# A change to a kernel

A Trainium2 kernel in raw Bass. Each change is traced through the code before it is run; then its result is given, and at the end why.

## The inputs

The reference program's inputs, by name, type and shape:

~~~text
x: float32 [16, 112, 256]
ctx_1024: float32 [16, 375, 256]
fside_BxSxS2_0: float32 [16, 112, 375]
mask_BxSxS2_ik1: int32 [16, 112, 375]
g_xattn: float32 [1]
g_ffn: float32 [1]
L0_xattn_wq_k: float32 [256, 256]
L0_xattn_wq_b: float32 [256]
L0_xattn_wk_k: float32 [256, 256]
L0_xattn_wk_b: float32 [256]
L0_xattn_wv_k: float32 [256, 256]
L0_xattn_wv_b: float32 [256]
L0_xattn_wo_k: float32 [256, 256]
L0_xattn_wo_b: float32 [256]
L0_ffn_norm_weight: float32 [256]
L0_ffn_router_w: float32 [8, 256]
L0_ffn_sw1: float32 [256, 1024]
L0_ffn_sb1: float32 [1024]
L0_ffn_sw2: float32 [1024, 256]
L0_ffn_sb2: float32 [256]
L0_ffn_ew1: float32 [8, 256, 1024]
L0_ffn_eb1: float32 [8, 1024]
L0_ffn_ew2: float32 [8, 1024, 256]
L0_ffn_eb2: float32 [8, 256]
~~~

## The kernel

This version passes the check below. Parts that the changes do not touch are left out, as marked.

~~~python
from contextlib import ExitStack
import concourse.bass as bass
from concourse import mybir
F32, F16, I32 = mybir.dt.float32, mybir.dt.float16, mybir.dt.int32
ALU = mybir.AluOpType
ACT = mybir.ActivationFunctionType
AX = mybir.AxisListType
P = 128
B, S, D = 16, 112, 256
S2, H = 375, 16
DH = D // H
T = B * S
NT = T // P
NTP = 8
KC = 3
KP = S2 // KC
ND = D // P
E, F = 8, 1024
NF = F // P
TILE = 256
ST = T // TILE
RT = (2 * T + E * (TILE - 1)) // TILE
ZT = -(-(RT + 2) // (B - 2))
ROWS = ZT * (B - 2) * TILE
assert ROWS >= (RT + 2) * TILE
RW = 2 * D + 4
YPAD = 4
YROWS = YPAD + 2 * T
SMALLS = 9
ZEROS = B - 2
QB = 4
QC = B // QB
Q_TILES = [range(-(-c * QB * S // P), -(-(c + 1) * QB * S // P)) for c in range(QC)]
W_ORDER = (1, 0, 2, 3)
HI, LO = 0, 1
PASSES = ((HI, HI), (HI, LO), (LO, HI))
ORDER = [h + d for h in range(0, H, 4) for d in (0, 2, 1, 3)]
SLOT = 64
STACK = 3 * DH
Q_PARTS, K_PARTS = (HI, LO, HI), (HI, HI, LO)
BACK = 2
LN_EPS, RMS_EPS = 1e-5, 1e-8
BIG = 3.0e38
def flamingo_block(nc, x, ctx, gp, mask, g_xattn, g_ffn, wq, bq, wk, bk, wv, bv, wo, bo, nw, router,
# ... lines 45 to 47 left out
    k_scratch = nc.dram_tensor("k_scratch", (B, H, STACK, S2), F16, kind="Internal").ap()
    q_scratch = nc.dram_tensor("q_scratch", (H, STACK, T), F16, kind="Internal").ap()
    x_sent = nc.dram_tensor("x_sent", (ROWS, RW), F16, kind="Internal").ap()
    y_back = nc.dram_tensor("y_back", (YROWS, D), F32, kind="Internal").ap()
    with ExitStack() as st:
        def sb(name, shape, dt):
            return st.enter_context(nc.sbuf_tensor(name, shape, dt))
        def sem(name):
            return st.enter_context(nc.semaphore(name))
# ... lines 57 to 65 left out
        q_stack = arena[:, :].bitcast(F16).rearrange("p (j t) -> p j t", j=H // 2)
        hid32 = arena[:, 0:NF * TILE].rearrange("p (f n) -> p f n", f=NF)
        hid = arena[:, NF * TILE:2 * NF * TILE].bitcast(F16).rearrange("p (a f n) -> p a f n", a=2, f=NF)
        back = arena[:, 0:NT * 2 * D].rearrange("p (i c d) -> p i c d", i=NT, c=2)
        xn2 = arena[:, 0:NT * D].rearrange("p (i d) -> p i d", i=NT)
# ... lines 71 to 111 left out
        before = sb("before", [P, 2, NTP + NT, E], F32)
# ... lines 113 to 115 left out
        est_i = sb("est_i", [P, 2, E], I32)
        tile_of = sb("tile_of", [P, E + 2], I32)
        token_row = sb("token_row", [P, NT], I32)
        words = sb("words", [P, TILE // P, 2], F32)
        dest = sb("dest", [P, TILE // P], I32)
        slots = sb("slots", [P, 2, NT], I32)
        w1s = sb("w1s", [P, ND, F], F32)
# ... lines 123 to 127 left out
        PAD = 2 * DH
# ... lines 129 to 131 left out
        NX = 2 * ND * F // 2 // D
        xin = sb("xin", [P, TILE // P, RW], F16)
        xT = sb("xT", [P, 2 * ND, TILE], F16)
        y_sb = sb("y_sb", [P, TILE // P, D], F32)
        zero = y_sb[:, :, :].rearrange("p a d -> p (a d)").bitcast(F16)
        ps = st.enter_context(nc.psum_tensor("ps", [P, 8, 512], F32))
        SC, PT, OB, PR = (0, 1), (2, 3), (4, 5), (6, 7)
        in_x, in_w = [sem(f"in_x{n}") for n in range(2)], [sem(f"in_wa{n}") for n in range(4)]
        in_small, in_bias = sem("in_small"), sem("in_bias")
        in_ctx = [sem(f"in_ctx{p}") for p in range(2)]
        in_mask = [sem(f"in_mask{p}") for p in range(2)]
        in_gp = [sem(f"in_gp{p}") for p in range(2)]
        consts = sem("consts")
        dve_step, act_step = sem("dve_step"), sem("act_step")
        dve_ask, act_ask, act_gave = sem("dve_ask"), sem("act_ask"), sem("act_gave")
# ... lines 147 to 170 left out
        w1_hi, w1_lo, w2_hi, w2_lo = sem("w1_hi"), sem("w1_lo"), sem("w2_hi"), sem("w2_lo")
        x_in = sem("x_in")
        xT_mm, xT_made = sem("xT_mm"), sem("xT_made")
        h_mm, h_relu, h_hi, h_split = sem("h_mm"), sem("h_relu"), sem("h_hi"), sem("h_split")
        y_mm, y_made, y_out, y_free = sem("y_mm"), sem("y_made"), sem("y_out"), sem("y_free")
        words_taken, word_made, dest_cmp = sem("words_taken"), sem("word_made"), sem("dest_cmp")
        back_in = [sem(f"back_in{n}") for n in range(NT // BACK)]
        mixed, out_done = sem("mixed"), sem("out_done")
        block = st.enter_context(nc.Block())
        SC_FREE, PROBS_FREE, PT_FREE, AT_FREE, O_FREE, Y_FREE = 2, 4, 2, 2, 2, 1
        def bank(n, rows, cols):
            return ps[0:rows, n, 0:cols]
        def turned_ctx(k):
            return ps[:, PR[k], 0:KC * P].bitcast(F16).rearrange("p (a c n) -> p a c n", a=2, c=KC)
        def turned_sums(p):
            return ps[:, OB[p], 256:256 + ND * S].rearrange("p (c q) -> p c q", c=ND)
        @block.sync
        def _(sp):
            half = NT // 2
            w_of = (wq, wk, wv, wo)
            def load_x(n):
                rows = slice(n * half * P, (n + 1) * half * P)
                sp.dma_start(x_sb[:, n * half:(n + 1) * half], x_rows[rows].rearrange("(i p) d -> p i d", p=P)).then_inc(in_x[n], 16)
            def load_attention_weights(n):
                sp.dma_start(wstage[:, n], w_of[n].rearrange("(c p) n -> p c n", p=P)).then_inc(in_w[n], 16)
            def load_context(b, p):
                sp.dma_start(ctx_in[:, p], ctx[bass.ds(b, 1)].rearrange("a (c p) d -> p (a c) d", p=KP)).then_inc(in_ctx[p], 16)
            def load_sides(b, p):
                sp.dma_start(mask_in[:, p], mask[bass.ds(b, 1)].rearrange("a q k -> q (a k)")).then_inc(in_mask[p], 16)
                sp.dma_start(gp_in[:, p], gp[bass.ds(b, 1)].rearrange("a q k -> q (a k)")).then_inc(in_gp[p], 16)
            load_x(0)
            load_context(0, 0)
            load_attention_weights(W_ORDER[0])
            load_x(1)
            for to, of in ((bcol_in[0:2, :], bq), (bcol_in[2:4, :], bk)):
                sp.dma_start(to, of.rearrange("(c p) -> c p", p=P)).then_inc(in_bias, 16)
            load_attention_weights(W_ORDER[1])
            load_sides(0, 0)
            load_attention_weights(W_ORDER[2])
            load_attention_weights(W_ORDER[3])
            smalls = [(bv_in[:, :], bv.rearrange("(a n) -> a n", a=1)),
                      (bo_bc[:, :], bo.partition_broadcast(P)),
                      (nw_bc[:, :], nw.partition_broadcast(P)),
                      (b1_in[0:E], eb1), (b1_in[E:E + 1], sb1.rearrange("(a n) -> a n", a=1)),
                      (r_in[:, :], router),
                      (gates[:, 0:1], g_xattn.partition_broadcast(P)),
                      (gates[:, 1:2], g_ffn.partition_broadcast(P)),
                      (sb2_bc[:, :], sb2.partition_broadcast(P))]
            for to, of in smalls:
                sp.dma_start(to, of).then_inc(in_small, 16)
            load_context(1, 1)
            load_sides(1, 1)
            def restack_keys(b, p):
                for m in range(ND):
                    high, low = sp.compute_val(7 * b + 3 + m), sp.compute_val(2 * b + 1 + m)
                    sp.wait_ge(in_x[0], 16)
                    sp.wait_ge(prep_act, high)
                    sp.wait_ge(prep_lo, low)
                    heads = k_scratch[bass.ds(b, 1), m * H // ND:(m + 1) * H // ND].rearrange("a h r k -> (a h) r k")
                    for n, c in enumerate(K_PARTS):
                        sp.dma_start(heads[:, n * DH:(n + 1) * DH], kT[:, c, m]).then_inc(k_out, 16)
                    sp.wait_ge(k_out, 96 * b + 48 * m + 48)
                    for par in range(2):
                        lo, pairs = par * SLOT, slice(m * H // 2 // ND, (m + 1) * H // 2 // ND)
                        sp.dma_start(kst[lo:lo + STACK, p, pairs], heads.rearrange("(j e) r k -> e r j k", e=2)[par]
                                     ).then_inc(k_in[p][m], 16)
            def load_weights(e):
                if e > 0:
                    sp.wait_ge(w1_lo, e + 1)
                sp.dma_start(w1s[:, :, :], ew1[e].rearrange("(c p) f -> p c f", p=P)).then_inc(in_w1, 16)
                if e > 0:
                    sp.wait_ge(w2_lo, e + 1)
                sp.dma_start(w2s[:, :, :], ew2[e].rearrange("(c p) d -> p c d", p=P)).then_inc(in_w2, 16)
            restack_keys(0, 0)
            sp.wait_ge(gap_zero, 1)
            def restack_queries(c):
                cols = slice(c * QB * S, (c + 1) * QB * S)
                sp.wait_ge(q_hi, ND * (c + 1))
                sp.wait_ge(q_lo, ND * (c + 1))
                for m in range(ND):
                    for n, a in enumerate(Q_PARTS):
                        sp.dma_start(q_scratch[m * H // ND:(m + 1) * H // ND, n * DH:(n + 1) * DH, cols], qT[:, a, m, cols]).then_inc(q_out, 16)
                sp.wait_ge(q_out, 96 * (c + 1))
                for par in range(2):
                    sp.dma_start(q_stack[par * SLOT:par * SLOT + STACK, :, cols],
                                 q_scratch[:, :, cols].rearrange("(j e) r t -> e r j t", e=2)[par]).then_inc(q_in[c], 16)
            restack_queries(0)
            sp.wait_ge(sent_zero, 1)
            def send_zeros(t):
                sp.dma_start(x_sent[bass.ds(t * ZT * TILE, ZT * TILE)].rearrange("(a p) c -> p a c", p=P),
                             zero[:, 0:RW].unsqueeze(1).to_broadcast([P, ZT * TILE // P, RW])).then_inc(z_done, 16)
            def step(t, p, more):
                if more:
                    turned, next_t = sp.compute_val(7 * t + 5), sp.compute_val(t + 1)
                    sp.wait_ge(in_x[0], 16)
                    sp.wait_ge(prep_mm, turned)
                    sp.wait_ge(ctx_lo, next_t)
                    sp.wait_ge(neg_made, next_t)
                    load_context(t + 2, p)
                    load_sides(t + 2, p)
                restack_keys(t + 1, 1 - p)
                if isinstance(t, int) and t + 1 < QC:
                    restack_queries(t + 1)
                if isinstance(t, int) and t + 1 == QC:
                    sp.wait_ge(small_T, 2)
                    sp.dma_start(w1s[:, :, :], sw1.rearrange("(c p) f -> p c f", p=P)).then_inc(in_w1, 16)
                    sp.wait_ge(w_lo, 4)
                    sp.dma_start(w2s[:, :, :], sw2.rearrange("(c p) d -> p c d", p=P)).then_inc(in_w2, 16)
                if more:
                    send_zeros(t)
            for t in range(QC + 1):
                step(t, t % 2, True)
            with sp.Fori(QC // 2, B // 2 - 2) as i:
                step(2 * i + 1, 1, True)
                step(2 * i + 2, 0, True)
            step(B - 3, 1, True)
            step(B - 2, 0, False)
            sp.wait_ge(w1_lo, 1)
            sp.wait_ge(w2_lo, 1)
            load_weights(0)
            sp.wait_ge(av_made, H // 2 * B + AT_FREE)
            sp.dma_start(b2_bc, eb2.partition_broadcast(P)).then_inc(in_b2, 16)
            def load_tile(r):
                sp.dma_start(xin[:, :, :], x_sent[bass.ds(r * TILE, TILE)].rearrange("(a p) c -> p a c", p=P)).then_inc(x_in, 16)
            load_weights(1)
            sp.wait_ge(scattered, 16 * 2 * NT)
            load_tile(0)
            sp.wait_ge(xT_mm, 1)
            sp.wait_ge(words_taken, 1)
            load_tile(1)
            sp.wait_ge(tiles_made, 1)
            for e in range(E):
                first = sp.value_load(tile_of[0:1, e:e + 1], min_val=e, max_val=RT)
                end = sp.value_load(tile_of[0:1, e + 1:e + 2], min_val=e + 1, max_val=RT)
                if e + 2 < E:
                    load_weights(e + 2)
                with sp.Fori(first, end) as r:
                    taken = sp.compute_val(r + 2)
                    sp.wait_ge(in_x[0], 16)
                    sp.wait_ge(xT_mm, taken)
                    sp.wait_ge(words_taken, taken)
                    load_tile(r + 2)
            done = sp.compute_val(end + Y_FREE)
            sp.wait_ge(in_x[0], 16)
            sp.wait_ge(y_free, done)
            for n in range(NT // BACK):
                sp.dma_start(back[:, n * BACK:(n + 1) * BACK].rearrange("p i c d -> p i (c d)"),
                             y_back[YPAD + n * BACK * 2 * P:YPAD + (n + 1) * BACK * 2 * P].rearrange("(i p c) d -> p i (c d)", p=P, c=2)
                             ).then_inc(back_in[n], 16)
            for n in range(NT // BACK):
                sp.wait_ge(mixed, (n + 1) * BACK)
                rows, tiles = slice(n * BACK * P, (n + 1) * BACK * P), slice(n * BACK, (n + 1) * BACK)
                sp.dma_start(out_rows[rows].rearrange("(i p) d -> p i d", p=P), x_sb[:, tiles]).then_inc(out_done, 16)
            sp.wait_ge(out_done, 16 * NT // BACK)
        @block.gpsimd
        def _(pool):
            pool.memset(ident[:, :], 0.0).then_inc(consts, 1)
            pool.wait_ge(consts, 1)
            pool.affine_select(out=ident[:, :], in_=ident[:, :], compare_op=ALU.not_equal, fill=1.0,
                               base=0, pattern=[[-1, P]], channel_multiplier=1).then_inc(consts, 1)
            pool.wait_ge(consts, 2)
            pool.tensor_copy(ident16[:, :], ident[:, :]).then_inc(consts, 1)
            pool.memset(ones16[:, :], 1.0).then_inc(consts, 1)
            pool.wait_ge(consts, 4)
            pool.memset(arena[32:64, :], 0.0).then_inc(gap_zero, 1)
            pool.wait_ge(gap_zero, 1)
            def make_neg(b, p, n):
                loaded = pool.compute_val(16 * n)
                pool.wait_ge(consts, 4)
                pool.wait_ge(in_mask[p], loaded)
                pool.tensor_scalar(neg[:, p], mask_in[:, p], 1.0e9, -1.0e9, ALU.mult, ALU.add).then_inc(neg_made, 1)
            def take_queries(b, p):
                rows = slice(0, SLOT + STACK)
                pool.tensor_copy(qb[rows, p], q_stack[rows, :, bass.ds(b * S, S)]).then_inc(qb_made, 1)
            def split_context(b, p, n, turned):
                loaded = pool.compute_val(16 * n)
                now = pool.compute_val(b + 1)
                pool.wait_ge(consts, 4)
                pool.wait_ge(in_ctx[p], loaded)
                if turned is not None:
                    pool.wait_ge(prep_mm, turned)
                pool.tensor_copy(ctx_pair[:, HI], ctx_in[:, p]).then_inc(ctx_hi, 1)
                pool.wait_ge(consts, 4)
                pool.wait_ge(ctx_hi, now)
                pool.tensor_tensor(ctx_pair[:, LO], ctx_in[:, p], ctx_pair[:, HI], ALU.subtract).then_inc(ctx_lo, 1)
            split_context(0, 0, 1, None)
            make_neg(0, 0, 1)
            for w in (w1, w2):
                pool.memset(w[:, 1].rearrange("p a n c -> p (a n c)").bitcast(F32), 0.0).then_inc(pad_zero, 1)
            split_context(1, 1, 1, ND)
            make_neg(1, 1, 1)
            pool.memset(zero, 0.0).then_inc(sent_zero, 1)
            pool.wait_ge(gap_zero, 1)
            pool.wait_ge(q_in[0], 32)
            take_queries(0, 0)
            take_queries(1, 1)
            pool.memset(tri[:, :], 0.0).then_inc(consts, 1)
            pool.wait_ge(consts, 5)
            pool.affine_select(out=tri[:, :], in_=tri[:, :], compare_op=ALU.is_ge, fill=1.0,
                               base=0, pattern=[[-1, P]], channel_multiplier=1).then_inc(consts, 1)
            for e in range(E):
                pool.memset(order[:, e:e + 1], float(E - e)).then_inc(sum_zero, 1)
            pool.memset(before[:, :, :, :], 0.0).then_inc(sum_zero, 1)
            pool.memset(est[:, :, :], 0.0).then_inc(sum_zero, 1)
            pool.iota(token_row[:, :], [[2 * P, NT]], base=YPAD, channel_multiplier=2).then_inc(sum_zero, 1)
            pool.wait_ge(sum_zero, E + 3)
            def step(t, p, n):
                turned = pool.compute_val(7 * t + 9)
                split_context(t + 2, p, n, turned)
                done = pool.compute_val(16 * t + 16 + SC_FREE)
                pool.wait_ge(consts, 4)
                pool.wait_ge(sc_read, done)
                make_neg(t + 2, p, n)
                take_queries(t + 2, p)
            for t in range(4):
                if t == 2:
                    pool.wait_ge(q_in[1], 32)
                step(t, t % 2, t // 2 + 2)
            for c in range(2, QC):
                pool.wait_ge(q_in[c], 32)
            with pool.Fori(2, B // 2 - 1) as i:
                step(2 * i, 0, i + 2)
                step(2 * i + 1, 1, i + 2)
            pool.wait_ge(in_w1, 16)
            pool.tensor_copy(w1[:, 0, HI], w1s[:, :, :]).then_inc(w1_hi, 1)
            pool.wait_ge(in_w2, 16)
            pool.tensor_copy(w2[:, 0, HI], w2s[:, :, :]).then_inc(w2_hi, 1)
            def split_low(n, p):
                pool.wait_ge(w1_hi, n + 1)
                pool.tensor_tensor(w1[:, p, LO], w1s[:, :, :], w1[:, p, HI], ALU.subtract).then_inc(w1_lo, 1)
                pool.wait_ge(w2_hi, n + 1)
                pool.tensor_tensor(w2[:, p, LO], w2s[:, :, :], w2[:, p, HI], ALU.subtract).then_inc(w2_lo, 1)
# ... lines 403 to 412 left out
            for i in range(NT):
                for j in range(2):
                    pool.indirect_dma_start(x_sent[:, :], bass.IndirectOffsetOnAxis(ap=slots[:, j, i:i + 1], axis=0),
                                            xpair[:, i], None).then_inc(scattered, 16)
            pool.wait_ge(tiles_made, 1)
            for e in range(E):
                first = pool.value_load(tile_of[0:1, e:e + 1], min_val=e, max_val=RT)
                end = pool.value_load(tile_of[0:1, e + 1:e + 2], min_val=e + 1, max_val=RT)
                if e + 1 < E:
                    split_low(e + 2, e % 2)
                with pool.Fori(first, end) as r:
                    made, gone = pool.compute_val(2 * r + 2 * ST + 4), pool.compute_val(32 * r + 32)
                    pool.wait_ge(consts, 4)
                    pool.wait_ge(y_made, made)
                    for a in range(TILE // P):
                        pool.indirect_dma_start(y_back[:, :], bass.IndirectOffsetOnAxis(ap=dest[:, a:a + 1], axis=0),
                                                y_sb[:, a], None).then_inc(y_out, 16)
                    pool.wait_ge(consts, 4)
                    pool.wait_ge(y_out, gone)
                    pool.sem_inc(y_free, 1)
        @block.scalar
        def _(act):
            def weights_high(n):
                act.wait_ge(in_w[n], 16)
                act.activation(wpair[:, n, HI], wstage[:, n], ACT.Copy, scale=0.25 if n == 0 else 1.0).then_inc(w_hi, 1)
            def turned_high(tiles):
                for i in tiles:
                    act.wait_ge(xn_T, i + 1)
                    act.activation(xnT[:, HI, :, i * P:(i + 1) * P], bank(i % 4, P, D).rearrange("p (c t) -> p c t", c=ND),
                                   ACT.Copy).then_inc(xn_hi, 1)
            def queries_high(c):
                for m in range(ND):
                    act.wait_ge(q_mm, ND * c + m + 1)
                    act.activation(qT[:, HI, m, c * QB * S:(c + 1) * QB * S], bank(OB[m], P, QB * S), ACT.Identity,
                                   bias=bcol[:, m:m + 1]).then_inc(q_hi, 1)
            def prep_piece(b, k, p):
# ... lines 449 to 460 left out
                    if isinstance(b, int) and b == 0:
                        act.wait_ge(pad_zero, 2)
                    act.activation(head_columns(p, 0, 2), bank(PR[1], KP, 2 * D).rearrange("p (c h d) -> p c h d", c=2, h=H),
                                   ACT.Copy).then_inc(prep_act, 1)
                else:
                    act.activation(head_columns(p, 2, 3), bank(PR[0], KP, D).rearrange("p (c h d) -> p c h d", c=1, h=H),
                                   ACT.Copy).then_inc(prep_act, 1)
            def head_columns(p, first, end):
                return values_pad[p][:, first:end, 0:H * PAD].rearrange("p c (h e) -> p c h e", h=H)[:, :, :, DH:PAD]
            def take_sums(t, p):
                act.wait_ge(rT_mm, t + 1)
                act.wait_ge(o_read, t + O_FREE)
                act.activation(rT[:, :, :], turned_sums(p), ACT.Copy).then_inc(rT_made, 1)
            def split_out(t):
                act.wait_ge(o_read, t + 1 + O_FREE)
                act.activation(oT[:, HI, :, bass.ds(t * S, S)], o32[:, :, :], ACT.Copy).then_inc(oT_hi, 1)
            weights_high(W_ORDER[0])
            act.wait_ge(small_T, 1)
            act.activation(bcol[:, 0:2], bank(PR[0], P, 4)[:, 0:2], ACT.Copy, scale=0.25).then_inc(small_out, 1)
            act.activation(bcol[:, 2:4], bank(PR[0], P, 4)[:, 2:4], ACT.Copy).then_inc(small_out, 1)
            weights_high(W_ORDER[1])
            act.wait_ge(dve_ask, 1)
            act.activation(nrm[:, 1], nrm[:, 0], ACT.Sqrt).then_inc(act_gave, 1)
            for k in range(4):
                prep_piece(0, k, 0)
            turned_high(Q_TILES[0])
            turned_high(Q_TILES[1])
            queries_high(0)
            weights_high(W_ORDER[2])
            weights_high(W_ORDER[3])
            act.wait_ge(in_small, 16 * SMALLS)
            act.activation(bv_pair[:, HI], bv_in[:, :], ACT.Copy).then_inc(w_hi, 1)
            for c in range(1, QC):
                if c + 1 < QC:
                    turned_high(Q_TILES[c + 1])
                queries_high(c)
            for k in range(4, 7):
                prep_piece(0, k, 0)
            act.wait_ge(small_T, 3)
            act.activation(b1[:, :, :], bank(PT[0], P, NF * (E + 1)).rearrange("p (f e) -> p f e", f=NF), ACT.Copy).then_inc(small_out, 1)
            act.activation(routerT[:, HI], bank(PT[1], P, ND * E).rearrange("p (c e) -> p c e", c=ND), ACT.Copy).then_inc(small_out, 1)
            act.activation(gates[:, :], gates[:, :], ACT.Tanh).then_inc(act_gave, 1)
            def step(t, p, first=False, prep=True):
                act.wait_ge(rr_made, t + 1)
                pieces = {2: 0, 3: 1, 6: 2, 8: 3, 11: 4, 14: 5}
                for n in range(H):
                    act.wait_ge(sc_read, 16 * t + n + 1 + SC_FREE)
                    act.activation(probs[:, n % 4], probs[:, n % 4], ACT.Exp, bias=negmax[:, p, n:n + 1], scale=-1.0,
                                   accum_out=rowsum[:, p, ORDER[n]:ORDER[n] + 1]).then_inc(exp_made, 1)
                    if n == 0 and not first:
                        prep_piece(t, 6, p)
                    if prep and n in pieces:
                        prep_piece(t + 1, pieces[n], 1 - p)
                    if n == 5 and not first:
                        take_sums(t - 1, 1 - p)
                    if n == 8 and not first:
                        split_out(t - 1)
            step(0, 0, first=True)
            with act.Fori(0, B // 2 - 1) as i:
                step(2 * i + 1, 1)
                step(2 * i + 2, 0)
            step(B - 1, 1, prep=False)
            take_sums(B - 1, 1)
            split_out(B - 1)
            act.wait_ge(dve_ask, 2)
            act.activation(nrm[:, 1], nrm[:, 0], ACT.Sqrt).then_inc(act_gave, 1)
            def turned(i):
                act.wait_ge(n2_T, i + 1)
                act.activation(x2T[:, :, :, i * P:(i + 1) * P].rearrange("p a c t -> p (a c) t"),
                               ps[:, i % 4, 0:D].bitcast(F16).rearrange("p (c t) -> p c t", t=P), ACT.Copy).then_inc(n2_Ts, 1)
            act.wait_ge(root_made, 1)
            for i in range(NT):
                act.wait_ge(n2_made, i + 1)
                act.activation(xpair[:, i, 0:D], xn2[:, i], ACT.Copy, scale=nrm[:, 2, i:i + 1]).then_inc(n2_hi, 1)
                if i >= 2:
                    turned(i - 2)
            turned(NT - 2)
            turned(NT - 1)
            def split_high(n, p):
                act.wait_ge(in_w1, 16 * n + 16)
                act.activation(w1[:, p, HI], w1s[:, :, :], ACT.Copy).then_inc(w1_hi, 1)
            def activate(i, e):
                for f in range(NF):
                    act.wait_ge(h_mm, NF * i + (f | 1) + 1)
                    act.activation(hid32[:, f], ps[:, f // 2 % 4, f % 2 * TILE:(f % 2 + 1) * TILE], ACT.Relu,
                                   bias=b1[:, f, e:e + 1]).then_inc(h_relu, 1)
            def take_tile(r):
                act.wait_ge(xT_mm, r + 1)
                act.activation(xT[:, :, :], ps[:, 6, 0:2 * TILE].bitcast(F16).rearrange("p (c t) -> p c t", c=2 * ND),
                               ACT.Copy).then_inc(xT_made, 1)
            activate(0, E)
            split_high(1, 1)
            with act.Fori(1, ST) as i:
                activate(i, E)
            take_tile(0)
            act.wait_ge(dve_ask, 3)
            act.activation(top[:, 6:8], top[:, 6:8], ACT.Exp, scale=-1.0).then_inc(act_gave, 1)
            act.wait_ge(tiles_made, 1)
            for e in range(E):
                first = act.value_load(tile_of[0:1, e:e + 1], min_val=e, max_val=RT)
                end = act.value_load(tile_of[0:1, e + 1:e + 2], min_val=e + 1, max_val=RT)
                if e + 1 < E:
                    split_high(e + 2, e % 2)
                with act.Fori(first, end) as r:
                    activate(r + ST, e)
                    take_tile(r + 1)
        @block.tensor
        def _(pe):
            pe.wait_ge(consts, 3)
            pe.wait_ge(in_bias, 32)
            pe.transpose(bank(PR[0], P, 4), bcol_in[:, :], ident[0:4, 0:4]).then_inc(small_T, 1)
            def turn_x(tiles):
                for i in tiles:
                    pe.wait_ge(xn_made, i + 1)
                    if i >= 4:
                        pe.wait_ge(xn_lo, i - 3)
                    for c in range(ND):
                        mm = pe.transpose(ps[:, i % 4, c * P:(c + 1) * P], xn[:, i % NX, c * P:(c + 1) * P], ident[:, :])
                    mm.then_inc(xn_T, 1)
            def queries(c):
                pe.wait_ge(w_lo, 2)
                pe.wait_ge(xn_hi, Q_TILES[c].stop)
                pe.wait_ge(xn_lo, Q_TILES[c].stop)
                for m in range(ND):
                    if c > 0:
                        pe.wait_ge(q_lo, ND * (c - 1) + m + 1)
                    parts = [(w, a, k) for k in range(ND) for w, a in PASSES]
                    for j, (w, a, k) in enumerate(parts):
                        mm = pe.matmul(bank(OB[m], P, QB * S), wpair[:, 0, w, k, m * P:(m + 1) * P],
                                       xnT[:, a, k, c * QB * S:(c + 1) * QB * S], start=(j == 0), stop=(j == len(parts) - 1))
                    mm.then_inc(q_mm, 1)
            def turn_ctx(b, k):
                if k == 0:
                    pe.wait_ge(ctx_lo, b + 1)
                    if isinstance(b, int) and b == 0:
                        pe.wait_ge(small_out, 2)
                    else:
                        pe.wait_ge(prep_act, 7 * b)
                for a in range(2):
                    for c in range(KC):
                        mm = pe.transpose(turned_ctx(k)[:, a, c, 0:KP], ctx_pair[:, a, c, k * P:(k + 1) * P], ident16[0:KP, 0:KP])
                mm.then_inc(prep_mm, 1)
            def keys(b, m, part):
                if part == 0:
                    pe.wait_ge(prep_act, 7 * b + 2)
                    if isinstance(b, int) and b == 0 and m == 0:
                        pe.wait_ge(w_lo, 1)
                for j, (w, a) in enumerate(PASSES):
                    mm = pe.matmul(bank(PR[m], P, S2), wpair[:, 1, w, part, m * P:(m + 1) * P], ctxT[:, a, part],
                                   start=(part == 0 and j == 0), stop=(part == 1 and j == 2))
                if part == 1:
                    mm.then_inc(prep_mm, 1)
            def turn_gp(b, p, n):
                pe.wait_ge(in_gp[p], 16 * n)
                pe.wait_ge(prep_lo, 2 * b + 1)
                for c in range(KC):
                    mm = pe.transpose(ps[0:KP, PR[0], c * S:(c + 1) * S], gp_in[:, p, c * KP:(c + 1) * KP], ident[0:S, 0:S])
                mm.then_inc(prep_mm, 1)
            def vals(b, c, part):
                if c == 0 and part == 0:
                    pe.wait_ge(prep_lo, 2 * b + 2)
                    if isinstance(b, int) and b == 0:
                        pe.wait_ge(w_lo, 5)
                        pe.wait_ge(consts, 4)
                if c == 2 and part == 0:
                    pe.wait_ge(prep_act, 7 * b + 5)
                to = ps[0:KP, PR[0] if c == 2 else PR[1], c % 2 * D:c % 2 * D + D]
                if part == 0:
                    for a in range(2):
                        pe.matmul(to, ones16[0:1, 0:KP], bv_pair[0:1, a], start=(a == 0), stop=False)
                for j, (a, w) in enumerate(PASSES):
                    mm = pe.matmul(to, ctxT[:, a, part, c * KP:(c + 1) * KP], wpair[:, 2, w, part], start=False, stop=(part == 1 and j == 2))
                if part == 1 and c > 0:
                    mm.then_inc(prep_mm, 1)
            def prep_slot(b, n, p, loads):
                if n < 2:
                    turn_ctx(b, n)
                elif 3 <= n < 7:
                    keys(b, (n - 3) // 2, (n - 3) % 2)
                elif n == 8:
                    turn_gp(b, p, loads)
                elif 9 <= n < 15:
                    vals(b, (n - 9) // 2, (n - 9) % 2)
            def turn_sums(t, p):
                pe.wait_ge(rr_made, t + 1 + O_FREE)
                for c in range(ND):
                    mm = pe.transpose(turned_sums(p)[:, c], rrow[:, c * H // ND:(c + 1) * H // ND].rearrange("q h d -> q (h d)"),
                                      ident[0:S, 0:S])
                mm.then_inc(rT_mm, 1)
            def scores(t, n, p, loaded=None):
                h = ORDER[n]
                if n % (H // ND) == 0:
                    pe.wait_ge(k_in[p][n // (H // ND)], loaded)
                if n == 0:
                    pe.wait_ge(qb_made, t + 1)
                pe.wait_ge(sc_read, 16 * t + n + 1)
                rows = slice(h % 2 * SLOT, h % 2 * SLOT + STACK)
                pe.matmul(bank(SC[n % 2], S, S2), qb[rows, p, h // 2], kst[rows, p, h // 2], start=True, stop=True).then_inc(sc_made, 1)
            def turn_probs(t, n):
                pe.wait_ge(exp_made, 16 * t + n + 1)
                pe.wait_ge(pt_read, 16 * t + n + 1)
                for c in range(KC):
                    mm = pe.transpose(ps[0:KP, PT[n % 2], c * S:(c + 1) * S], probs[:, n % 4, c * KP:(c + 1) * KP], ident[0:S, 0:S])
                mm.then_inc(pt_made, 1)
            def values(t, n, p):
# ... lines 666 to 669 left out
                for c in range(KC):
                    for k in (n, n + 1):
                        h = ORDER[k]
                        half, row = h // (H // ND), h % (H // ND) // 2 * PAD
                        first = h * PAD + (DH if h % 2 == 0 else 0)
                        mm = pe.matmul(ps[row:row + PAD, OB[p], half * S:(half + 1) * S], values_pad[p][:, c, first:first + PAD],
                                       probsT[:, k % 4, c], start=(h % 2 == 0 and c == 0), stop=(h % 2 == 1 and c == KC - 1))
                mm.then_inc(av_made, 1)
# ... lines 678 to 696 left out
            for n in range(4):
                scores(0, n, 0, 32)
            def step(t, p, loads, loaded, loaded_next, first=False, prep=True):
                for n in range(H):
                    turn_probs(t, n)
                    if n + 4 < H:
                        scores(t, n + 4, p, loaded)
                    elif prep:
                        scores(t + 1, n + 4 - H, 1 - p, loaded_next)
                    if n % 2 == 0:
                        if n > 0:
                            values(t, n - 2, p)
                        elif not first:
                            values(t - 1, H - 2, 1 - p)
                    if n == 3 and not first:
                        turn_sums(t - 1, 1 - p)
                    if prep:
                        prep_slot(t + 1, n, 1 - p, loads)
            pe.wait_ge(small_out, 4)
            pe.wait_ge(w_lo, 6)
            step(0, 0, 1, 32, 32, first=True)
            with pe.Fori(0, B // 2 - 1) as i:
                step(2 * i + 1, 1, i + 2, i * 32 + 32, i * 32 + 64)
                step(2 * i + 2, 0, i + 2, i * 32 + 64, i * 32 + 64)
# ... lines 721 to 733 left out
            def route(i):
                pe.wait_ge(n2_Ts, i + 1)
                parts = [(a, w, k) for k in range(ND) for a in range(2) for w in range(2)]
                for j, (a, w, k) in enumerate(parts):
                    mm = pe.matmul(ps[:, PR[1], P + i * E:P + (i + 1) * E], x2T[:, a, k, i * P:(i + 1) * P], routerT[:, w, k],
                                   start=(j == 0), stop=(j == len(parts) - 1))
                mm.then_inc(rl_mm, 1)
# ... lines 741 to 752 left out
            def turn_tile(r):
                pe.wait_ge(x_in, 16 * r + 16)
                for a in range(TILE // P):
                    for c in range(2 * ND):
                        mm = pe.transpose(ps[:, 6, 0:2 * TILE].bitcast(F16)[:, c * TILE + a * P:c * TILE + (a + 1) * P],
                                          xin[:, a, c * P:(c + 1) * P], ident16[:, :])
                mm.then_inc(xT_mm, 1)
            def hidden(p, rows):
                for f in range(NF):
                    parts = [(w, a, k) for k in range(ND) for w, a in PASSES]
                    for j, (w, a, k) in enumerate(parts):
                        mm = pe.matmul(ps[:, f // 2 % 4, f % 2 * TILE:(f % 2 + 1) * TILE], w1[:, p, w, k, f * P:(f + 1) * P],
                                       rows(a, k), start=(j == 0), stop=(j == len(parts) - 1))
                    mm.then_inc(h_mm, 1)
            def results(i, p):
                for a in range(TILE // P):
                    pe.wait_ge(y_made, 2 * i + a + 1)
                    for f in range(NF):
                        if a == 0 and f % 2 == 0:
                            pe.wait_ge(h_split, (NF // 2) * i + f // 2 + 1)
                        for j, (u, w) in enumerate(PASSES):
                            mm = pe.matmul(ps[:, 4 + a, 0:D], hid[:, u, f, a * P:(a + 1) * P], w2[:, p, w, f],
                                           start=(f == 0 and j == 0), stop=(f == NF - 1 and j == 2))
                    mm.then_inc(y_mm, 1)
            def shared_tile(i):
                hidden(0, lambda a, k: x2T[:, a, k, bass.ds(i * TILE, TILE)])
                if isinstance(i, int) and i == 0:
                    rank_pairs()
                if isinstance(i, int) and i == ST - 1:
                    turn_tile(0)
                results(i, 0)
            def rank_pairs():
                pe.wait_ge(consts, 6)
                pe.wait_ge(cnt_made, 1)
                rk = bank(PR[1], P, NT * E)
                pe.matmul(rk, tri[:, :], count16[:, 0].rearrange("p i e -> p (i e)"), start=True, stop=False)
                pe.matmul(rk, ones16[:, :], count16[:, 1].rearrange("p i e -> p (i e)"), start=False, stop=True).then_inc(rank_mm, 1)
                pe.matmul(ps[:, PR[1], NT * E:(NT + 1) * E], ones16[:, :], count16[:, 2, 0], start=True, stop=True).then_inc(rank_mm, 1)
            pe.wait_ge(w1_lo, 1)
            pe.wait_ge(w2_lo, 1)
            shared_tile(0)
            with pe.Fori(1, ST - 1) as i:
                shared_tile(i)
            shared_tile(ST - 1)
            pe.wait_ge(tiles_made, 1)
            for e in range(E):
                first = pe.value_load(tile_of[0:1, e:e + 1], min_val=e, max_val=RT)
                end = pe.value_load(tile_of[0:1, e + 1:e + 2], min_val=e + 1, max_val=RT)
                p = (e + 1) % 2
                pe.wait_ge(w1_lo, e + 2)
                pe.wait_ge(w2_lo, e + 2)
                with pe.Fori(first, end) as r:
                    pe.wait_ge(xT_made, r + 1)
                    hidden(p, lambda a, k: xT[:, a * ND + k])
# ... lines 807 to 809 left out
        def _(dve):
            steps = [0]
            def then(ins):
                steps[0] += 1
                ins.then_inc(dve_step, 1)
                dve.wait_ge(dve_step, steps[0])
            def inverse_root(gave):
                dve.wait_ge(act_gave, gave)
                then(dve.reciprocal(nrm[:, 3], nrm[:, 1]))
                then(dve.tensor_tensor(nrm[:, 3], nrm[:, 3], nrm[:, 0], ALU.mult))
                then(dve.tensor_tensor(nrm[:, 3], nrm[:, 3], nrm[:, 1], ALU.add))
                then(dve.tensor_scalar(nrm[:, 3], nrm[:, 3], 0.5, None, ALU.mult))
                then(dve.reciprocal(nrm[:, 2], nrm[:, 3]))
            for i in range(NT):
                if i % (NT // 2) == 0:
                    dve.wait_ge(in_x[i // (NT // 2)], 16)
                last = dve.bn_stats(stats[:, i], x_sb[:, i])
            then(last)
# ... lines 828 to 831 left out
            def weights_low(n):
                dve.wait_ge(w_hi, W_ORDER.index(n) + 1)
                if n == 0:
                    dve.scalar_tensor_tensor(wpair[:, 0, LO], wstage[:, 0], 0.25, wpair[:, 0, HI], ALU.mult, ALU.subtract).then_inc(w_lo, 1)
                else:
                    dve.tensor_tensor(wpair[:, n, LO], wstage[:, n], wpair[:, n, HI], ALU.subtract).then_inc(w_lo, 1)
            def norm_x(tiles):
                for i in tiles:
                    if i >= NX:
                        dve.wait_ge(xn_T, i - NX + 1)
                    dve.tensor_scalar(xn[:, i % NX], x_sb[:, i], mv[:, i, 0:1], nrm[:, 2, i:i + 1], ALU.subtract, ALU.mult).then_inc(xn_made, 1)
            def turned_low(tiles):
                for i in tiles:
                    dve.wait_ge(xn_hi, i + 1)
                    cols = slice(i * P, (i + 1) * P)
                    dve.tensor_tensor(xnT[:, LO, :, cols], bank(i % 4, P, D).rearrange("p (c t) -> p c t", c=ND),
                                      xnT[:, HI, :, cols], ALU.subtract).then_inc(xn_lo, 1)
            def queries_low(c):
                for m in range(ND):
                    dve.wait_ge(q_hi, ND * c + m + 1)
                    cols = slice(c * QB * S, (c + 1) * QB * S)
                    dve.scalar_tensor_tensor(qT[:, LO, m, cols], bank(OB[m], P, QB * S), bcol[:, m:m + 1], qT[:, HI, m, cols],
                                             ALU.add, ALU.subtract).then_inc(q_lo, 1)
            def keys_low(b, m):
                dve.wait_ge(prep_act, 7 * b + 3 + m)
                dve.scalar_tensor_tensor(kT[:, LO, m], bank(PR[m], P, S2), bcol[:, 2 + m:3 + m], kT[:, HI, m],
                                         ALU.add, ALU.subtract).then_inc(prep_lo, 1)
# ... lines 859 to 887 left out
            def mask_scores(t, n, p):
                if n == 0:
                    dve.wait_ge(neg_made, t + 1)
                head = dve.compute_val(16 * t + n + 1)
                dve.wait_ge(neg_made, 1)
                dve.wait_ge(sc_made, head)
                dve.wait_ge(pt_made, head)
                dve.tensor_tensor_reduce(probs[:, n % 4], bank(SC[n % 2], S, S2), neg[:, p], -1.0, BIG, ALU.add, ALU.min,
                                         negmax[:, p, n:n + 1]).then_inc(sc_read, 1)
            def weigh(t, n, p):
                dve.wait_ge(pt_made, 16 * t + n + 1 + PROBS_FREE)
                dve.wait_ge(av_made, 8 * t + n // 2 - 1 + AT_FREE)
                dve.tensor_tensor(probsT[:, n % 4], bank(PT[n % 2], KP, KC * S).rearrange("p (c q) -> p c q", c=KC),
                                  gpT[:, p], ALU.mult).then_inc(pt_read, 1)
            def invert_sums(t, p):
                dve.wait_ge(exp_made, 16 * t + 16)
                if not (isinstance(t, int) and t == 0):
                    dve.wait_ge(rT_mm, t)
                dve.reciprocal(rinv[:, :], rowsum[:, p]).then_inc(ri_made, 1)
                dve.wait_ge(ri_made, t + 1)
                dve.tensor_copy(rrow[:, :, :], rinv[:, :].unsqueeze(2).to_broadcast([S, H, DH])).then_inc(rr_made, 1)
            def divide(t, p):
                dve.wait_ge(av_made, 8 * t + 8 + AT_FREE)
                dve.wait_ge(rT_made, t + 1)
                dve.tensor_tensor(o32[:, :, :], bank(OB[p], P, ND * S).rearrange("p (c q) -> p c q", c=ND), rT[:, :, :],
                                  ALU.mult).then_inc(o_read, 1)
            def split_out(t):
                dve.wait_ge(oT_hi, t + 1)
                cols = bass.ds(t * S, S)
                dve.tensor_tensor(oT[:, LO, :, cols], o32[:, :, :], oT[:, HI, :, cols], ALU.subtract).then_inc(oT_lo, 1)
            for n in range(3):
                mask_scores(0, n, 0)
            def step(t, p, first=False, prep=True):
                for n in range(H):
                    if n + 3 < H:
# ... lines 923 to 926 left out
                    if prep and n in (5, 7):
                        keys_low(t + 1, (n - 5) // 2)
                    if n == 1 and not first:
                        invert_sums(t - 1, 1 - p)
                    if n == 6 and not first:
                        divide(t - 1, 1 - p)
                    if n == 9 and not first:
                        split_out(t - 1)
            step(0, 0, first=True)
            with dve.Fori(0, B // 2 - 1) as i:
                step(2 * i + 1, 1)
                step(2 * i + 2, 0)
# ... lines 939 to 957 left out
            def center(tiles):
                for i in tiles:
                    dve.scalar_tensor_tensor(xn2[:, i], x_sb[:, i], mv[:, i, 0:1], nw_bc[:, :], ALU.subtract, ALU.mult).then_inc(n2_made, 1)
# ... lines 961 to 971 left out
            def spread(col):
                return col.unsqueeze(2).to_broadcast([P, NT, E])
            def choose(src, n):
                then(dve.tensor_reduce(top[:, n], src, AX.X, ALU.max))
                then(dve.tensor_tensor(rt[:, 3], src, spread(top[:, n]), ALU.is_equal))
                then(dve.tensor_tensor(rt[:, 3], rt[:, 3], order[:, :].unsqueeze(1).to_broadcast([P, NT, E]), ALU.mult))
                then(dve.tensor_reduce(top[:, 2 + n], rt[:, 3], AX.X, ALU.max))
                then(dve.tensor_tensor(rt[:, n], rt[:, 3], spread(top[:, 2 + n]), ALU.is_equal))
            def running(buf, n, pad, steps):
                for k in range(steps):
                    src, to = buf(k % 2), buf((k + 1) % 2)
                    then(dve.tensor_tensor(to[:, pad:pad + n], src[:, pad:pad + n], src[:, pad - 2 ** k:pad - 2 ** k + n], ALU.add))
# ... lines 984 to 992 left out
            def place_pairs():
                dve.wait_ge(rank_mm, 2)
                then(dve.tensor_scalar(est_i[:, 0, :], ps[:, PR[1], NT * E:(NT + 1) * E], 1.0, float(TILE - 1), ALU.max, ALU.add))
                then(dve.tensor_scalar(est_i[:, 1, :], est_i[:, 0, :], TILE.bit_length() - 1, None, ALU.arith_shift_right))
                then(dve.tensor_copy(est[:, 0, E:2 * E], est_i[:, 1, :]))
                running(lambda k: est[:, k], E, E, 3)
                dve.tensor_copy(tile_of[:, 0:E + 1], est[:, 1, E - 1:2 * E]).then_inc(tiles_made, 1)
                then(dve.tensor_scalar(est[:, 4, 0:E], est[:, 1, E - 1:2 * E - 1], float(TILE), None, ALU.mult))
                then(dve.tensor_tensor(rt[:, 4], bank(PR[1], P, NT * E).rearrange("p (i e) -> p i e", e=E),
                                       est[:, 4, 0:E].unsqueeze(1).to_broadcast([P, NT, E]), ALU.add))
# ... lines 1003 to 1008 left out
            def split_hidden(i):
                for g in range(NF // 2):
                    two = slice(2 * g, 2 * g + 2)
                    dve.wait_ge(h_relu, NF * i + 2 * g + 2)
                    dve.tensor_copy(hid[:, HI, two], hid32[:, two]).then_inc(h_hi, 1)
                    dve.wait_ge(h_hi, (NF // 2) * i + g + 1)
                    dve.tensor_tensor(hid[:, LO, two], hid32[:, two], hid[:, HI, two], ALU.subtract).then_inc(h_split, 1)
            def split_high(n, p):
                dve.wait_ge(in_w2, 16 * n + 16)
                dve.tensor_copy(w2[:, p, HI], w2s[:, :, :]).then_inc(w2_hi, 1)
            def shared_tile(i):
                split_hidden(i)
                for a in range(TILE // P):
                    dve.wait_ge(y_mm, 2 * i + a + 1)
                    row = bass.ds(2 * i + a, 1)
                    dve.scalar_tensor_tensor(x_sb[:, row].rearrange("p a d -> p (a d)"), ps[:, 4 + a, 0:D], gates[:, 1:2],
                                             x_sb[:, row].rearrange("p a d -> p (a d)"), ALU.mult, ALU.add).then_inc(y_made, 1)
# ... lines 1026 to 1032 left out
            then(dve.tensor_tensor(x_sb[:, :, :], x_sb[:, :, :], sb2_bc[:, :].unsqueeze(1).to_broadcast([P, NT, D]), ALU.add))
            with dve.Fori(3, ST) as i:
                shared_tile(i)
            dve.wait_ge(act_gave, 4)
# ... lines 1037 to 1045 left out
            def take_words(r):
                dve.wait_ge(x_in, 16 * r + 16)
                dve.tensor_copy(words[:, :, :], xin[:, :, 2 * D:RW].bitcast(F32)).then_inc(words_taken, 1)
            take_words(0)
            dve.wait_ge(tiles_made, 1)
            for e in range(E):
                first = dve.value_load(tile_of[0:1, e:e + 1], min_val=e, max_val=RT)
                end = dve.value_load(tile_of[0:1, e + 1:e + 2], min_val=e + 1, max_val=RT)
                if e + 1 < E:
                    split_high(e + 2, e % 2)
                with dve.Fori(first, end) as r:
                    split_hidden(r + ST)
                    dve.wait_ge(words_taken, r + 1)
                    dve.wait_ge(y_free, r + Y_FREE)
                    dve.scalar_tensor_tensor(dest[:, :], words[:, :, 1], float(E - e), words[:, :, 0], ALU.not_equal, ALU.add).then_inc(dest_cmp, 1)
                    dve.wait_ge(dest_cmp, 2 * r + 1)
                    dve.tensor_scalar(dest[:, 1:2], dest[:, 1:2], 2.0, None, ALU.max).then_inc(dest_cmp, 1)
                    take_words(r + 1)
                    for a in range(TILE // P):
                        dve.wait_ge(y_mm, 2 * r + 2 * ST + a + 1)
                        dve.tensor_tensor(y_sb[:, a], ps[:, 4 + a, 0:D], b2_bc[:, e], ALU.add).then_inc(y_made, 1)
# ... lines 1067 to 1071 left out
_INS = ['x', 'ctx_1024', 'fside_BxSxS2_0', 'mask_BxSxS2_ik1', 'g_xattn', 'g_ffn', 'L0_xattn_wq_k', 'L0_xattn_wq_b',
# ... lines 1073 to 1075 left out
_OUTS = [((B, S, D), 'float32')]
def kernel(**inputs):
    import numpy as _np
    import concourse.bacc as _bacc
    from concourse import mybir as _mybir
    from concourse.bass_utils import run_bass_kernel_spmd as _run
    nc = _bacc.Bacc("TRN2", target_bir_lowering=False, num_devices=1)
    arrays, args = {}, []
    for name in _INS:
        a = _np.ascontiguousarray(inputs[name])
        arrays[f"in_{name}_dram"] = a
        args.append(nc.dram_tensor(f"in_{name}_dram", a.shape, _mybir.dt.from_np(a.dtype), kind="ExternalInput").ap())
    for i, (shape, dtype) in enumerate(_OUTS):
        dt = _mybir.dt.from_np(_np.dtype(dtype))
        args.append(nc.dram_tensor(f"out_{i}_dram", shape, dt, kind="ExternalOutput").ap())
# ... lines 1091 to 1095 left out
~~~

## The check

Each version is built for the chip and then run in the instruction-level simulator with its race detector on. The run must end, and the outputs must be finite and agree with the reference within bounds. A version can fail by a data race, a semaphore race, a deadlock, NaN or inf, wrong values, a read of memory that it has not written, or a refusal by the build. The simulator fills memory that was never written with NaN and refuses most reads of bytes that still belong to an earlier tile.

## Change 1, to the kernel above

~~~diff
--- before.py
+++ after.py
@@ -290,26 +290,13 @@
             load_weights(0)
             sp.wait_ge(av_made, H // 2 * B + AT_FREE)
             sp.dma_start(b2_bc, eb2.partition_broadcast(P)).then_inc(in_b2, 16)
-            def load_tile(r):
-                sp.dma_start(xin[:, :, :], x_sent[bass.ds(r * TILE, TILE)].rearrange("(a p) c -> p a c", p=P)).then_inc(x_in, 16)
             load_weights(1)
             sp.wait_ge(scattered, 16 * 2 * NT)
-            load_tile(0)
-            sp.wait_ge(xT_mm, 1)
-            sp.wait_ge(words_taken, 1)
-            load_tile(1)
+            sp.dma_start(xin[:, :, :], x_sent[0:TILE].rearrange("(a p) c -> p a c", p=P)).then_inc(x_in, 16)
             sp.wait_ge(tiles_made, 1)
-            for e in range(E):
-                first = sp.value_load(tile_of[0:1, e:e + 1], min_val=e, max_val=RT)
-                end = sp.value_load(tile_of[0:1, e + 1:e + 2], min_val=e + 1, max_val=RT)
-                if e + 2 < E:
-                    load_weights(e + 2)
-                with sp.Fori(first, end) as r:
-                    taken = sp.compute_val(r + 2)
-                    sp.wait_ge(in_x[0], 16)
-                    sp.wait_ge(xT_mm, taken)
-                    sp.wait_ge(words_taken, taken)
-                    load_tile(r + 2)
+            for e in range(2, E):
+                load_weights(e)
+            end = sp.value_load(tile_of[0:1, E:E + 1], min_val=E, max_val=RT)
             done = sp.compute_val(end + Y_FREE)
             sp.wait_ge(in_x[0], 16)
             sp.wait_ge(y_free, done)
@@ -548,13 +535,17 @@
                 act.wait_ge(xT_mm, r + 1)
                 act.activation(xT[:, :, :], ps[:, 6, 0:2 * TILE].bitcast(F16).rearrange("p (c t) -> p c t", c=2 * ND),
                                ACT.Copy).then_inc(xT_made, 1)
+            def load_tile(r):
+                act.dma_start(xin[:, :, :], x_sent[bass.ds(r * TILE, TILE)].rearrange("(a p) c -> p a c", p=P)).then_inc(x_in, 16)
             activate(0, E)
             split_high(1, 1)
             with act.Fori(1, ST) as i:
                 activate(i, E)
-            take_tile(0)
             act.wait_ge(dve_ask, 3)
             act.activation(top[:, 6:8], top[:, 6:8], ACT.Exp, scale=-1.0).then_inc(act_gave, 1)
+            take_tile(0)
+            act.wait_ge(words_taken, 1)
+            load_tile(1)
             act.wait_ge(tiles_made, 1)
             for e in range(E):
                 first = act.value_load(tile_of[0:1, e:e + 1], min_val=e, max_val=RT)
@@ -564,6 +555,13 @@
                 with act.Fori(first, end) as r:
                     activate(r + ST, e)
                     take_tile(r + 1)
+                    taken = act.compute_val(r + 2)
+                    act.wait_ge(consts, 3)
+                    act.wait_ge(words_taken, taken)
+                    load_tile(r + 2)
+            loaded = act.compute_val(end * 16 + 32)
+            act.wait_ge(consts, 3)
+            act.wait_ge(x_in, loaded)
         @block.tensor
         def _(pe):
             pe.wait_ge(consts, 3)
~~~

### Trace

1. The hunks in order.
   - SP hunk: `load_tile` leaves SP. A static load of `x_sent[0:TILE]` into `xin` remains (`x_in` +16). SP's per-expert `Fori` goes, with its waits on `xT_mm` and `words_taken`. `load_weights(2..7)` become straight-line, and `end` is read once from `tile_of[0:1, E:E+1]`.
   - ACT hunk A: `load_tile` is defined on `act`. `take_tile(0)` moves below the `top` Exp, followed by a wait `words_taken` 1 and `load_tile(1)`.
   - ACT hunk B: each trip ends with `taken = r + 2`, a wait on `consts` 3, a wait on `words_taken`, and `load_tile(r + 2)`. After all experts ACT waits `x_in` ≥ `end * 16 + 32`.

2. SP's static load. `sp.wait_ge(scattered, 16 * 2 * NT)` = 448 still precedes it, so the 28 scatters have landed. The slice has 256 rows of RW = 516 halves, rearranged to [128, 2, 516], which is the shape of `xin`. It is the first write of `xin`. `x_in` becomes 16.

3. SP's weights. Can running ahead overwrite `w1s` too early? `load_weights(2)` waits `w1_lo` ≥ 3. The third increment is pool's `split_low(2, 0)`, whose subtract reads `w1s` after `w1_hi` ≥ 3, so both readers are done. A middle case is `load_weights(5)`, which waits `w1_lo` 6, from pool's stage e=3 (`split_low(5, 1)`). The last, `load_weights(7)`, waits 8, from stage e=5. The `w2s` side has the same guard on `w2_lo`. Order comes from these waits, not from SP's former tile loop. Pool's stages need DVE, PE and ACT, and those need tile loads that now come from ACT, so an SP stall in `load_weights(e + 2)` no longer holds expert e's tiles back.

4. SP's `value_load`. Column E=8 is written by `dve.tensor_copy(tile_of[:, 0:E + 1], ...)` with `tiles_made`, and SP waits `tiles_made` 1 first. min_val=E equals the old e=7 form `min_val=e + 1`. The value is the old `end`.

5. SP's tail. The removed waits had told SP that `xT_mm` and `words_taken` reached end+1. Does the load into `back` depend on them? `back` covers arena words 0..7167; `hid32` is 0..2047 and `hid` 2048..4095. `sp.wait_ge(y_free, done)` stands behind pool's `y_out`, behind `y_made` of the last tile, behind `y_mm`, and PE waited `h_split` for that tile. Every access to `hid32` and `hid` is therefore over. `y_back` is complete by `y_out` too. `xin` is not in `arena`, so a trailing ACT load cannot touch `back`.

6. ACT start: is there a cycle? ACT waits `dve_ask` 3, runs Exp and gives `act_gave` 4; DVE waits `act_gave` 4 after its shared tiles, and `take_words(0)` comes later. Had Exp stayed below the wait on `words_taken` 1, those two would have blocked each other; the new order puts Exp first. The line that issues `dve_ask` 3 is left out, but the old ACT also waited for it before anything routed, and the only event delayed by the move is `xT_made` 1, which in the printed code is awaited only in PE's routed loop. Then `take_tile(0)` waits `xT_mm` 1: PE's `turn_tile(0)` waits `x_in` 16, which comes from SP. `words_taken` 1 needs only `x_in` 16 and DVE's progress. This start moves forward.

7. Bank 6. `take_tile(0)` reads `ps[:, 6]` later than before. The next PE write there is the turning of tile 1 in the routed loop (its call is in left-out lines), and that loop opens with `pe.wait_ge(xT_made, r + 1)`, which needs `take_tile(0)` complete. Tile 1 also cannot turn before `x_in` 32, issued by ACT after `take_tile(0)`.

8. WAR on `xin`, load 1. The readers of tile 0 are PE's transposes (`xT_mm` 1, on the last one) and DVE's `take_words(0)` (`words_taken` 1). ACT waits both before `load_tile(1)`; the first wait sits inside `take_tile(0)`. The Trainium skill's PSUM page says a sequencer instruction goes ahead once prior engine instructions are dispatched, not complete. Does that break the guard? The activation may still be running, but it reads PSUM bank 6 and writes `xT`, not `xin`. Its semaphore wait lies ahead of it in the stream. So the DMA needs only the waits, and both precede it.

9. Loop trips.
   - r=0: `activate(14 // 2 = 7, 0)`, then `take_tile(1)` waits `xT_mm` 2, which follows `x_in` 32 (load 1). Then `words_taken` 2 from DVE's `take_words(1)`, then load 2 gives `x_in` 48.
   - r=5: `xT_mm` 7, `words_taken` 7, load 7, `x_in` 128.
   - r=end-1: `xT_mm` end+1, `words_taken` end+1, load end+1, total 16·(end+2).

   The final wait, 16·end+32, equals that total exactly. With end ≤ RT = 5624 // 256 = 21 the last tile index is 22, and 23 tiles are covered by `ROWS >= (RT + 2) * TILE`.

10. Could the new ACT wait on `words_taken` r+2 close a loop? DVE trip r does `split_hidden(r + ST)`, fed by the `h_relu` that ACT gave earlier in this same trip. It then waits `y_free` r+1, which is pool's finish of tile r-1. That needs `y_made` and `y_mm` of tile r-1. PE's `results` of tile r-1 come before `hidden` of tile r, whose `h_mm` ACT has already consumed. `take_words(r + 1)` waits `x_in` 16(r+2), from the load ACT issued one trip earlier. DVE performs it before its waits on `y_mm` for r. PE's position for `turn_tile(r+1)` is left out, but it needs only that same earlier load and a free bank 6. Nothing waits on a later ACT instruction.

11. Expert boundaries on ACT. `split_high(e + 2, e % 2)` waits `in_w1` 16(e+3), from `load_weights(e + 1)` on SP. For e=0 that is `load_weights(1)`, issued before the tile load; for e=6, `load_weights(7)`, freed by pool stage 5. The in-flight tile load does not use `w1s`. The overwrite of `w1[:, e % 2, HI]` still follows the last `h_mm` of expert e-1, since ACT consumed it.

12. `x_in` now has two issuing queues. The Trainium skill's DMA page warns that two DMAs in flight on one semaphore can fill each other's count. Can loads overlap? Load r+2 is issued after `xT_mm` r+2 and `words_taken` r+2; both PE and DVE had passed `x_in` 16(r+2), the full sum of loads 0..r+1. Load 1 follows SP's load by the same chain. One DMA is in flight at a time, so no intermediate value is ambiguous.

13. DRAM order for ACT's reads. ACT never waits `scattered`. The order reaches it through SP's `scattered` wait, load 0, `x_in` 16, PE's transpose, `xT_mm` 1 and ACT's wait. That chain is complete before `load_tile(1)`.

14. Legality. ACT-issued plain DMA is hardware DGE with matching F16 types and no transpose, which the DMA page permits. `bass.ds(r * TILE, TILE)` was used in the same form on SP. `consts` ends at 6, so the wait for 3 is met long before. `act.compute_val` on `end * 16 + 32` is ordinary register arithmetic; `end` is the last loaded value, from column 8.

15. Forecast. No fault was found. The riskiest new access is ACT's write of `xin` for tile r+2 against PE's and DVE's reads of tile r+1; `act.wait_ge(xT_mm, r + 1)` inside `take_tile(r + 1)` (value r+2) and `act.wait_ge(words_taken, taken)` close it. The residual risk lies in the left-out PE and DVE lines. The version should pass.

Verdict before the run: it passes the check (chance of passing: 85 in 100).

### Result

The version passed the check.

## Why change 1 passed

A near version failed with a semaphore race:

~~~text
SemaphoreRace: The program ends on core 0 but no engine of the core is ordered after these semaphore increments. Wait for each on core 0 before the program ends (a plain Pool drain also waits for Pool's own DMAs):
  semaphore $189 x_in: Activation (I-2336) (incremented it to 304)
~~~

From that version to this one:

~~~diff
--- before.py
+++ after.py
@@ -560,4 +560,7 @@
                     act.wait_ge(words_taken, taken)
                     load_tile(r + 2)
+            loaded = act.compute_val(end * 16 + 32)
+            act.wait_ge(consts, 3)
+            act.wait_ge(x_in, loaded)
         @block.tensor
         def _(pe):
~~~

With tile loads moved to ACT, the easiest break is the last one. Trip r issues `load_tile(r + 2)`, so the final trip loads tile end+1, one beyond the last tile turned by `take_tile(r + 1)`. In the printed lines no compute engine needs its `x_in` count. Loads 0 to end+1 bring `x_in` to 16·(end+2), and `loaded = act.compute_val(end * 16 + 32)` is the same number; `act.wait_ge(x_in, loaded)` makes ACT outlive the load.

The near version lacks those lines. Its message names ACT's increment to 304 = 16·19, so end was 17 and the unwaited load was tile 18. The rule, as the message applies it to this load, is that some engine must be ordered after each DMA's increment before the program ends.

In the original, SP issued that load and later waited `out_done` for its own stores. Likely this covered it: the DMA page says a completion increment lands after every earlier write from the same SDMA engine, though it also says that completion is not FIFO per issuing engine. The message shows the checker does not extend that cover to ACT's load.

Inside the loop, `xin` is kept right by the `xT_mm` wait in `take_tile(r + 1)` and by `act.wait_ge(words_taken, taken)`: both readers of tile r+1 finish before tile r+2 arrives.

On a chip. No chip run of this version is shown, and a pass in the simulator leaves that open.

The trace in hindsight. The forecast was right. Step 9 decided it, by matching the final wait to the total 16·(end+2); it did not say that dropping the wait would leave the last increment unordered at the end of the program. Steps 8 and 12 close the overwrite of `xin` and the shared count. Steps 6, 7 and 10 rested partly on left-out PE and DVE lines: the issue of `dve_ask` 3, the place of `turn_tile(r + 1)`, and PE's `results` in the routed loop. The pass settles those doubts for the checker only. The near version's 304 is a multiple of 16 and fits step 9's count if end is 17, but `end` itself is not printed.

To carry over. When DMA loads with prefetch move to another issuing engine, count the increments through the last prefetched tile and check that some engine waits for that full total before the program ends, since later waits on the old queue may have covered it.
